# A change to a kernel

A Trainium2 kernel in raw Bass. Each change is traced through the code before it is run; then its result is given, and at the end why.

## The inputs

From the reference program:

~~~python
kernel_name = 'mk_xattn_ffn_d1_seqx_r4_36ae3f'
~~~

The reference program's inputs, by name, type and shape:

~~~text
x: float32 [4, 512, 512]
ctx_512: float32 [4, 512, 128]
L0_xattn_W0: float32 [8, 128, 64]
L0_xattn_a_self0: float32 [8, 64]
L0_xattn_a_neigh0: float32 [8, 64]
L0_xattn_b0: float32 [8, 64]
L0_xattn_W1: float32 [8, 512, 64]
L0_xattn_a_self1: float32 [8, 64]
L0_xattn_a_neigh1: float32 [8, 64]
L0_xattn_b1: float32 [8, 64]
L0_ffn_w_gating: float32 [2, 512, 2048]
L0_ffn_w_linear: float32 [2048, 512]
~~~

## The kernel

This version passes the check below. Parts that the changes do not touch are left out, as marked.

~~~python
from contextlib import ExitStack
import concourse.bass as bass
from concourse import mybir
P = 128
F32 = mybir.dt.float32
BF16 = mybir.dt.bfloat16
FP8 = mybir.dt.float8e4
U32 = mybir.dt.uint32
I32 = mybir.dt.int32
RADD = bass.bass_isa.ReduceOp.add
RMAX = bass.bass_isa.ReduceOp.max
ALU = mybir.AluOpType
ACT = mybir.ActivationFunctionType
AX = mybir.AxisListType
LRELU_ALPHA = 0.2
MASK_VAL = -1e10
LN_EPS = 1e-5
# ... lines 18 to 23 left out
    def add(self, k=1):
        self.n += k
        return self.base + self.n
def dense_program(nc, T):
    x, ctx_in, out = T["x"], T["ctx"], T["out"]
    B, N, D = x.shape
    FI = ctx_in.shape[2]
    H, _, O = T["W0"].shape
    HID = T["wg"].shape[2]
    NT = N // P
    KD = D // P
    HB = HID // P
    assert H * O == D and FI == P and N == 512 and D == 512
    with ExitStack() as st:
        def sb(name, shape, dt=F32):
            return st.enter_context(nc.sbuf_tensor("d_" + name, shape, dt))
        def ps(name, shape, dt=F32):
            return st.enter_context(nc.psum_tensor("d_" + name, shape, dt))
        def sem(name):
            return st.enter_context(nc.semaphore("d_" + name))
        ident = sb("ident", [P, P])
        ident_b = sb("ident_b", [P, P], BF16)
        ones8 = sb("ones8", [H, P])
        W = [sb("W0", [P, 1, D]), sb("W1", [P, KD, D])]
# ... lines 48 to 50 left out
        w_gating = sb("w_gating", [P, 2 * KD, HID], BF16)
        w_linear = sb("w_linear", [P, HB, D], BF16)
        x_t = sb("x_t", [P, NT, D])
        ctx_t = sb("ctx_t", [P, NT, FI])
# ... lines 55 to 76 left out
        gate16 = sb("gate16", [P, N], BF16)
        gelu16 = sb("gelu16", [P, N], BF16)
        up16 = sb("up16", [P, N], BF16)
        act16 = sb("act16", [P, N], BF16)
        acts = sb("acts", [P, HB, N], BF16)
# ... lines 82 to 120 left out
        gate16_ready = sem("gate16_ready")
        gelu_ready = sem("gelu_ready")
        acts_ready = sem("acts_ready")
        fvec = sem("fvec")
        down_ready = sem("down_ready")
        out_ready = sem("out_ready")
        STAGES = 2 * KD + HB // KD
        stage = work[:, :, :].rearrange("p a b -> p (a b)")
# ... lines 129 to 265 left out
        def _(dve):
# ... lines 267 to 277 left out
                    def step(ins):
                        ins.then_inc(vec, 1)
                        dve.wait_ge(vec, count.add())
# ... lines 281 to 285 left out
            with dve.Fori(0, B) as b:
                count = Count(b * VEC_N + 3 * STAGES)
                def step(ins):
                    ins.then_inc(vec, 1)
                    dve.wait_ge(vec, count.add())
                def spacer():
                    V.memset(stat[:, 7:8], 0.0)
                def moments(src, n):
                    for t in range(NT):
                        last = V.bn_stats(bn6[:, t, :], src[:, t, :])
                    step(last)
                    spacer()
                    for t in range(NT):
                        last = V.bn_aggr(mv[:, t, :], bn6[:, t, :])
                    step(last)
                    V.tensor_scalar(std[:, :], mv[:, :, 1], LN_EPS, None, ALU.add).then_inc(var_ready, 1)
                    dve.wait_ge(std_ready, b * 2 + n)
                    step(V.reciprocal(rstd[:, :], std[:, :]))
# ... lines 304 to 311 left out
                for l in range(2):
# ... lines 313 to 323 left out
                    V.tensor_copy(attn_nT[:, :], ps_bc[0:H, :]).then_inc(vec, 1)
                    attn_nT_written = count.add()
                    with dve.Fori(0, H) as h:
                        j = b * (2 * H) + h + l * H
                        hcount = Count(j * HVEC_N)
                        def hstep(ins):
                            ins.then_inc(hvec, 1)
                            dve.wait_ge(hvec, hcount.add())
                        dve.wait_ge(vec, attn_nT_written)
                        V.tensor_scalar(attn_nT1[:, :], attn_nT[:, :], ident[0:H, bass.ds(h, 1)], None,
                                        ALU.mult).then_inc(row_picked, 1)
                        dve.wait_ge(row_spread, j + 1)
                        for t in range(NT):
# ... lines 337 to 342 left out
                            V.tensor_scalar(stat[:, 0:1], stat[:, 2:3], -1.0, None, ALU.mult).then_inc(max_ready, 1)
# ... lines 344 to 350 left out
                    for t in range(NT):
                        last = V.tensor_tensor(gat[:, t, :], gat[:, t, :], bias[:, l, :], ALU.add)
# ... lines 353 to 355 left out
                    last = V.scalar_tensor_tensor(out=gat[:, :, :], in0=work[:, :, :], scalar=-1.0, in1=gat[:, :, :],
                                                  op0=ALU.add, op1=ALU.max)
                    if l == 0:
                        last.then_inc(hidden_ready, 1)
# ... lines 360 to 365 left out
                for t in range(NT):
                    last = V.tensor_scalar(xq8[:, t, :], x_t[:, t, :], mv[:, t, 0:1], rstd[:, t:t + 1],
# ... lines 368 to 371 left out
                with dve.Fori(0, HB) as hb:
                    f = b * HB + hb
                    fcount = Count(f * FVEC_N)
                    def fstep(ins):
                        ins.then_inc(fvec, 1)
                        dve.wait_ge(fvec, fcount.add())
                    dve.wait_ge(gate_ready, b * HB + hb + 1)
                    V.tensor_copy(gate16[:, :], ps_big[:, 0, :]).then_inc(gate16_ready, 1)
                    fstep(V.tensor_copy(up16[:, :], ps_big[:, 1, :]))
                    dve.wait_ge(gelu_ready, f + 1)
                    fstep(V.tensor_tensor(act16[:, :], gelu16[:, :], up16[:, :], ALU.mult))
                    quantise(acts[:, bass.ds(hb, 1), :], act16[:, :], e1[:, :], e2[:, :], fstep).then_inc(acts_ready, 1)
                    fstep(V.tensor_copy(stat[:, 5:6], mv[:, 0, 0:1]))
                    assert fcount.n == FVEC_N
                dve.wait_ge(down_ready, b + 1)
                dve.wait_ge(stored, b * 16)
                for t in range(NT):
                    step(V.tensor_copy(y16[:, :], ps_big[:, t, :]))
                    ins = V.tensor_tensor(out_t[:, t, :], x_t[:, t, :], y16[:, :], ALU.add)
                    if t < NT - 1:
                        step(ins)
                ins.then_inc(out_ready, 1)
                assert count.n == VEC_N
def fast_program(nc, T, bad_flag):
    x, ctx_in, out = T["x"], T["ctx"], T["out"]
    B, N, D = x.shape
    FI = ctx_in.shape[2]
    H, _, O = T["W0"].shape
    HID = T["wg"].shape[2]
    NT, KD, HB = N // P, D // P, HID // P
# ... lines 402 to 407 stand in the diff
        def sem(name):
            return st.enter_context(nc.semaphore("f_" + name))
        ident = sb("ident", [P, P])
        ident_b = sb("ident_b", [P, P], BF16)
        ones = sb("ones", [P, 1])
        x_t = sb("x_t", [P, B * NT, D])
        top8 = sb("top8", [P, B * NT, 8])
# ... lines 415 to 421 stand in the diff
        bias0 = sb("bias0", [P, KD])
        bias1 = sb("bias1", [P, D])
        h_T = sb("h_T", [P, 2, KD, N])
# ... lines 425 to 430 stand in the diff
        std0 = sb("std0", [P, B * NT])
        bn1 = sb("bn1", [P, B * NT, 6])
        mv1 = sb("mv1", [P, B * NT, 2])
        var1 = sb("var1", [P, B * NT])
        std1 = sb("std1", [P, B * NT])
        rstd1 = sb("rstd1", [P, B * NT])
        xq8 = sb("xq8", [P, NT, D], FP8)
# ... lines 438 to 458 stand in the diff
        row = sb("row", [P, 4, B * NT])
# ... lines 460 to 470 stand in the diff
        bias_loaded = sem("bias_loaded")
        late_loaded = sem("late_loaded")
        stage_loaded = [sem(f"stage_loaded{i}") for i in range(RING)]
        consts_zero = sem("consts_zero")
        ident_ready = sem("ident_ready")
        vec = sem("vec")
        src1_ready = sem("src1_ready")
# ... lines 478 to 485 stand in the diff
        std0_ready = sem("std0_ready")
        var_ready = sem("var_ready")
# ... lines 488 to 542 stand in the diff
                    ins = sp.dma_start(stage[:, i % RING, :].rearrange("p (k n) -> p k n", k=KD), wl_dram[i - 2 * KD])
                ins.then_inc(stage_loaded[i % RING], 16)
            for l in range(2):
                for s, name in enumerate(("as", "an")):
                    sp.dma_start(a_vec[:, s, l, :],
# ... lines 548 to 554 stand in the diff
        def _(pool):
            G = nc.gpsimd
            G.memset(ones[:, :], 1.0).then_inc(consts_zero, 1)
            G.memset(ident[:, :], 0.0).then_inc(consts_zero, 1)
            pool.wait_ge(consts_zero, 2)
            G.affine_select(out=ident[:, :], in_=ident[:, :], compare_op=ALU.not_equal, fill=1.0,
# ... lines 561 to 635 stand in the diff
                            mm = pe.matmul(dst[:, :], h_T[:, b % 2, k, t * P:(t + 1) * P], W1[:, k, :],
                                           start=(k == 0), stop=(k == KD - 1))
                        mm.then_inc(ready, 1)
                elif kind == "X":
                    pe.wait_ge(xqb_ready, b + 1)
                    for k in range(KD):
                        dst, ready = take((step, k))
                        for t in range(NT):
                            mm = pe.transpose(dst[:, :].bitcast(BF16)[:, t * P:(t + 1) * P],
# ... lines 645 to 713 stand in the diff
                    act.wait_ge(var0_ready, 1)
                    S.activation(std0[:, :], var0[:, :], ACT.Sqrt).then_inc(std0_ready, 1)
                act.wait_ge(var_ready, b + 1)
                S.activation(std1[:, b * NT:(b + 1) * NT], var1[:, b * NT:(b + 1) * NT], ACT.Sqrt).then_inc(std_ready, 1)
            def widen(b):
# ... lines 719 to 725 stand in the diff
                    for k in range(KD):
                        exp_part((step, k), bias0[:, k:k + 1])
# ... lines 728 to 751 stand in the diff
            count = Count(0)
            done = {}
            def did(name, ins):
                ins.then_inc(vec, 1)
                done[name] = count.add()
            def after(*names):
                dve.wait_ge(vec, max(done[n] for n in names))
# ... lines 759 to 781 stand in the diff
                        tile = (f"D{b}", s)
                        n = ELU[tile]
                        dve.wait_ge(exp_ready, n + 1)
# ... lines 785 to 802 stand in the diff
                        did(("min", n), V.tensor_scalar(e[:, n % DE, :], e[:, n % DE, :], 1.0, -1.0, ALU.min, ALU.add))
                    if 2 <= s < NT + 2:
# ... lines 805 to 821 stand in the diff
                    ins = V.bn_aggr(mv1[:, t, :], bn1[:, t, :])
                step(ins)
                V.tensor_scalar(var1[:, b * NT:(b + 1) * NT], mv1[:, b * NT:(b + 1) * NT, 1], LN_EPS, None,
                                ALU.add).then_inc(var_ready, 1)
            def normalise(b):
                dve.wait_ge(std_ready, b + 1)
                step(V.reciprocal(rstd1[:, b * NT:(b + 1) * NT], std1[:, b * NT:(b + 1) * NT]))
                if b:
                    dve.wait_ge(xqb_ready, b)
                for t in range(NT):
                    i = b * NT + t
                    ins = V.tensor_scalar(xq8[:, t, :], x_t[:, i, :], mv1[:, i, 0:1], rstd1[:, i:i + 1],
# ... lines 834 to 864 stand in the diff
                dve.wait_ge(bounds_reduced, 3)
                dve.wait_ge(std0_ready, 1)
                s = [small[:, 8 * i:8 * i + 1] for i in range(8)]
                step(V.tensor_reduce(small[:, 2:4], bound_all[:, :, 0, :], AX.X, ALU.max))
                step(V.tensor_tensor(s[1], small[:, 2:3], small[:, 3:4], ALU.add))
                step(V.tensor_reduce(row[:, 0:1, :].rearrange("p a (s h) -> p (a s) h", s=2),
# ... lines 871 to 877 stand in the diff
                step(V.scalar_tensor_tensor(out=s[6], in0=s[2], scalar=s[4], in1=s[5], op0=ALU.mult, op1=ALU.add))
                step(V.tensor_scalar(s[7], s[6], 2.0 * 1.01, 200.0 + ROUNDING, ALU.mult, ALU.add))
                step(V.reciprocal(row[:, 0, :], std0[:, :]))
                step(V.tensor_tensor(row[:, 1, :], top8[:, :, 0], top8[:, :, 1], ALU.subtract))
                step(V.tensor_tensor(row[:, 1, :], row[:, 1, :], row[:, 0, :], ALU.mult))
                step(V.tensor_tensor(row[:, 2, :], top8[:, :, 0], mv0[:, :, 0], ALU.subtract))
                step(V.tensor_tensor(row[:, 2, :], row[:, 2, :], row[:, 0, :], ALU.mult))
                step(V.tensor_scalar(row[:, 2, :], row[:, 2, :], ROUNDING, s[7], ALU.mult, ALU.add))
                step(V.tensor_scalar(row[:, 1, :], row[:, 1, :], -0.999 * MASK_VAL, None, ALU.mult))
# ... lines 887 to 903 stand in the diff
        bad_flag = st.enter_context(nc.sbuf_tensor("bad_flag", [P, 2], I32))
        fast_program(nc, T, bad_flag)
        redo = nc.values_load(bad_flag[0:1, 0:1], min_val=0, max_val=1)
# ... lines 907 to 915 left out
def kernel(**inputs):
# ... lines 917 to 922 left out
    for short, name in _INS.items():
        a = _np.ascontiguousarray(inputs[name])
        arrays[f"in_{name}_dram"] = a
        T[short] = nc.dram_tensor(f"in_{name}_dram", a.shape, _mybir.dt.from_np(a.dtype), kind="ExternalInput").ap()
    T["out"] = nc.dram_tensor("out_dram", inputs["x"].shape, _mybir.dt.float32, kind="ExternalOutput").ap()
# ... lines 928 to 930 left out
~~~

## The check

Each version is built for the chip and then run in the instruction-level simulator with its race detector on. The run must end, and the outputs must be finite and agree with the reference within bounds. A version can fail by a data race, a semaphore race, a deadlock, NaN or inf, wrong values, a read of memory that it has not written, or a refusal by the build. The simulator fills memory that was never written with NaN and refuses most reads of bytes that still belong to an earlier tile. The race detector takes semaphore waits and drains, with what follows from them, as order. Queue order serves between TensorE's matmuls and transposes, except in the row-tile case below; on another engine it does not order a compute instruction's write after an earlier compute instruction's read, whatever the distance. It also counts as data races, when nothing orders them, two engines on one PSUM bank and 32-partition quadrant, reads included; two matmuls from different row tiles of one tiling mode into one bank and quadrant; and two Pool instructions in which different Q7 cores both read or both write the same 16 partitions, the cores being counted from each operand's start partition. A wait on an engine's compute instruction covers its earlier compute instructions. Most reads of SBUF or PSUM bytes last written under another tensor's name are refused, padding included.

## Change 1, to the kernel above

~~~diff
--- before.py
+++ after.py
@@ -402,6 +402,7 @@
     NP = 2 * KD + HB // KD
     RING = 3
     DE = 4
+    BANKS = 4
     with ExitStack() as st:
         def sb(name, shape, dt=F32):
             return st.enter_context(nc.sbuf_tensor("f_" + name, shape, dt))
@@ -415,7 +416,7 @@
         at8 = sb("at8", [P, B * NT, 8], U32)
         src1 = sb("src1", [P, B * NT], U32)
         src2 = sb("src2", [P, B * NT], U32)
-        ctx_g = sb("ctx_g", [P, B * NT, FI])
+        ctx_t = sb("ctx_t", [P, B * NT, FI])
         ctx_T = sb("ctx_T", [P, 2, N])
         W0 = sb("W0", [P, D])
         W1 = sb("W1", [P, KD, D])
@@ -425,6 +426,7 @@
         y = sb("y", [P, DE, N])
         e = sb("e", [P, DE, N])
         g = sb("g", [P, DE, N])
+        g_src = sb("g_src", [P, NT, N])
         bn0 = sb("bn0", [P, B * NT, 6])
         mv0 = sb("mv0", [P, B * NT, 2])
         var0 = sb("var0", [P, B * NT])
@@ -438,21 +440,24 @@
         xqb = sb("xqb", [P, NT, D], BF16)
         x_T = sb("x_T", [P, 2, KD, N], BF16)
         stage = sb("stage", [P, RING, HID])
-        square = sb("square", [P, HID], BF16)
         w_gating = sb("w_gating", [P, 2 * KD, HID], FP8)
         w_linear = sb("w_linear", [P, HB, D], FP8)
-        gelu = sb("gelu", [P, 2, N], BF16)
+        gate16 = sb("gate16", [P, 2, N], BF16)
+        gelu16 = sb("gelu16", [P, 2, N], BF16)
+        up16 = sb("up16", [P, 3, N], BF16)
+        act16 = sb("act16", [P, 2, N], BF16)
         acts = sb("acts", [P, 2, HB, N], FP8)
         a_vec = sb("a_vec", [P, 2, 2, D])
-        prod = sb("prod", [P, 1 + KD, D])
         score_w = sb("score_w", [P, 2, 1 + KD, H])
-        w0_abs = sb("w0_abs", [P, D])
-        ctx_all = prod[:, :, :].rearrange("p a b -> p (a b)")[:, 0:NT * B * FI]
+        spare = stage[:, :, :].rearrange("p a b -> p (a b)")
+        prod = spare[:, 0:(1 + KD) * D].rearrange("p (c d) -> p c d", d=D)
+        w0_abs = spare[:, (1 + KD) * D:(2 + KD) * D]
+        w0_sum = spare[:, (2 + KD) * D:(3 + KD) * D]
+        square = spare[:, (3 + KD) * D:(3 + KD) * D + HID // 2].bitcast(BF16)
         w_sumsq = sb("w_sumsq", [P, NP])
         out_sum = sb("out_sum", [P, B * NT])
         bound = sb("bound", [P, 2 * (1 + KD) * H])
         bound_all = sb("bound_all", [P, 2, 1 + KD, H])
-        w0_sum = sb("w0_sum", [P, D])
         peak = sb("peak", [P, 2])
         peak_all = sb("peak_all", [P, 2])
         small = sb("small", [P, 64])
@@ -460,11 +465,11 @@
         ok = sb("ok", [P, 2 * B * NT + NP])
         ok_min = sb("ok_min", [P, 1])
         bad = sb("bad", [P, 1])
-        gat_ps = [st.enter_context(nc.psum_tensor(f"f_gat{i}", [P, 512], F32)) for i in range(2)]
+        bank_ps = [st.enter_context(nc.psum_tensor(f"f_bank{i}", [P, 512], F32)) for i in range(BANKS)]
         gate_ps = [st.enter_context(nc.psum_tensor(f"f_gate{i}", [P, 512], F32)) for i in range(2)]
         up_ps = [st.enter_context(nc.psum_tensor(f"f_up{i}", [P, 512], F32)) for i in range(2)]
-        down_ps = [st.enter_context(nc.psum_tensor(f"f_down{i}", [P, 512], F32)) for i in range(2)]
-        src_table = nc.dram_tensor("f_src_table", [B * N, 1], U32).ap()
+        src_table = [nc.dram_tensor(f"f_src_table{b}", [N, 1], U32).ap() for b in range(B)]
+        g_table = [nc.dram_tensor(f"f_g_table{b}", [N, D], F32).ap() for b in range(B)]
         x_loaded = [sem(f"x_loaded{b}") for b in range(B)]
         W0_loaded = sem("W0_loaded")
         W1_loaded = sem("W1_loaded")
@@ -478,8 +483,11 @@
         table_written = [sem(f"table_written{b}") for b in range(B)]
         src2_loaded = [sem(f"src2_loaded{b}") for b in range(B)]
         ctx_loaded = [sem(f"ctx_loaded{b}") for b in range(B)]
-        gat_ready = [sem(f"gat_ready{i}") for i in range(2)]
-        gat_free = [sem(f"gat_free{i}") for i in range(2)]
+        g_written = [sem(f"g_written{i}") for i in range(DE)]
+        g_gathered = [sem(f"g_gathered{b}") for b in range(B)]
+        g_used = sem("g_used")
+        filled = [sem(f"filled{i}") for i in range(BANKS)]
+        drained = [sem(f"drained{i}") for i in range(BANKS)]
         exp_ready = sem("exp_ready")
         elu_done = sem("elu_done")
         var0_ready = sem("var0_ready")
@@ -488,55 +496,73 @@
         std_ready = sem("std_ready")
         xq_ready = sem("xq_ready")
         xqb_ready = sem("xqb_ready")
-        w_cast = sem("w_cast")
+        w_cast = {engine: sem(f"w_cast_{engine}") for engine in ("act", "dve", "pool")}
         w_squared = sem("w_squared")
         gate_up_ready = sem("gate_up_ready")
+        gate16_ready = sem("gate16_ready")
         gelu_ready = sem("gelu_ready")
+        up16_ready = sem("up16_ready")
+        act16_ready = sem("act16_ready")
         act_ready = sem("act_ready")
-        down_ready = sem("down_ready")
-        out_ready = sem("out_ready")
         stored = sem("stored")
         prod_ready = sem("prod_ready")
         prod_used = sem("prod_used")
-        ctx_all_loaded = sem("ctx_all_loaded")
         bound_ready = sem("bound_ready")
         bounds_reduced = sem("bounds_reduced")
         bad_ready = sem("bad_ready")
         bad_summed = sem("bad_summed")
         flag_ready = sem("flag_ready")
-        PLAN = ["C0", "C1", "D0", "D1", "E0", "C2", "D2", "E1", "X0", "C3", "D3", "U0", "E2", "X1",
-                "N0", "U1", "E3", "X2", "N1", "U2", "X3", "N2", "U3", "N3"]
-        tiles = [(s, i) for s in PLAN if s[0] in "CDEX" for i in range({"C": 1, "D": KD, "E": NT, "X": KD}[s[0]])]
-        GAT = {tile: (n % 2, n // 2 + 1) for n, tile in enumerate(tiles)}
+        PLAN = ["C0", "D0", "C1", "D1", "E0", "C2", "D2", "E1", "C3", "D3", "E2", "X0", "U0", "E3", "X1",
+                "U1", "N0", "X2", "U2", "N1", "X3", "U3", "N2", "N3"]
+        tiles = [(s, i) for s in PLAN if s[0] != "U" for i in range({"C": 1, "D": KD, "E": NT, "X": KD, "N": NT}[s[0]])]
+        BANK = {tile: (n % BANKS, n // BANKS + 1) for n, tile in enumerate(tiles)}
         ELU_TILES = [t for t in tiles if t[0][0] in "DE"]
         ELU = {tile: n for n, tile in enumerate(ELU_TILES)}
         E_COUNT = {tile: n + 1 for n, tile in enumerate(t for t in tiles if t[0][0] == "E")}
-        ACT_PLAN = ["C0", "C1", "D0", "W", "D1", "W", "E0", "S0", "C2", "D2", "W", "Q0", "E1", "S1", "X0", "C3", "D3",
-                    "W", "Q1", "U0", "E2", "S2", "X1", "Q2", "U1", "E3", "S3", "X2", "Q3", "U2", "X3", "U3"]
-        DVE_PLAN = ["D0", "D1", "E0", "D2", "L0", "E1", "D3", "L1", "U0", "E2", "N0", "L2", "U1", "F0", "E3", "N1", "L3",
-                    "U2", "N2", "G0", "U3", "N3"]
+        ACT_PLAN = ["C0", "D0", "C1", "D1", "E0", "K0", "K1", "C2", "D2", "E1", "K3", "K4", "C3", "D3", "S0", "E2",
+                    "K6", "K7", "Q0", "S1", "X0", "Q1", "U0", "S2", "E3", "X1", "Q2", "U1", "S3", "W0", "W1", "W2", "W3",
+                    "X2", "Q3", "U2", "W4", "W5", "W6", "W7", "X3", "U3", "W8", "W9", "W10", "W11"]
+        DVE_PLAN = [("D0",), ("D1",), ("E0", "A0", "A1", "A2", "A3", "B0"), ("D2",),
+                    ("E1", "A4", "A5", "A6", "A7", "K2", "B1"), ("D3",), ("R0",), ("L0",),
+                    ("E2", "A8", "A9", "A10", "A11", "K5", "B2"), ("R1",), ("L1",), ("U0",), ("R2",), ("L2",),
+                    ("E3", "A12", "A13", "A14", "A15", "B3"), ("U1",), ("N0", "R3"), ("L3",), ("U2",),
+                    ("N1", "F0", "F1", "F2"), ("U3",), ("N2", "G0"), ("N3",)]
+        CASTER = {i: "pool" if i >= 2 * KD else "dve" if i in (2, 5) else "act" for i in range(NP)}
+        E_ORDER = [s for s in PLAN if s[0] == "E"]
+        def wait_cast(engine, i):
+            engine.wait_ge(w_cast[CASTER[i]], sum(CASTER[j] == CASTER[i] for j in range(i + 1)))
+        def cast_into(i):
+            return w_gating[:, i, :] if i < 2 * KD else \
+                w_linear[:, (i - 2 * KD) * KD:(i - 2 * KD + 1) * KD, :].rearrange("p a b -> p (a b)")
         block = st.enter_context(nc.Block())
         @block.sync
         def _(sp):
-            sp.dma_start(x_t[:, 0:NT, :], x[0].rearrange("(t p) d -> p t d", p=P)).then_inc(x_loaded[0], 16)
-            sp.dma_start(x_t[:, NT:2 * NT, :], x[1].rearrange("(t p) d -> p t d", p=P)).then_inc(x_loaded[1], 16)
+            def load_ctx(b):
+                sp.dma_start(ctx_t[:, b * NT:(b + 1) * NT, :],
+                             ctx_in[b].rearrange("(t p) f -> p t f", p=P)).then_inc(ctx_loaded[b], 16)
+            def load_x(b):
+                sp.dma_start(x_t[:, b * NT:(b + 1) * NT, :],
+                             x[b].rearrange("(t p) d -> p t d", p=P)).then_inc(x_loaded[b], 16)
+            load_ctx(0)
             sp.dma_start(W0[:, :].rearrange("p (h o) -> p h o", h=H),
                          T["W0"].rearrange("h f o -> f h o")).then_inc(W0_loaded, 16)
-            for b in range(2, B):
-                sp.dma_start(x_t[:, b * NT:(b + 1) * NT, :],
-                             x[b].rearrange("(t p) d -> p t d", p=P)).then_inc(x_loaded[b], 16)
             sp.dma_start(bias0[:, :], T["b0"].rearrange("h o -> (h o)").rearrange("(k p) -> p k", p=P),
                          allow_slow_non_contiguous=True).then_inc(bias_loaded, 16)
             sp.dma_start(bias1[:, :], T["b1"].rearrange("h o -> (h o)").partition_broadcast(P)).then_inc(bias_loaded, 16)
+            load_ctx(1)
             for k in range(KD):
                 sp.dma_start(W1[:, k, :].rearrange("p (h o) -> p h o", h=H),
                              T["W1"][:, k * P:(k + 1) * P, :].rearrange("h f o -> f h o")).then_inc(W1_loaded, 16)
+            load_x(0)
+            for b in range(2, B):
+                load_ctx(b)
             wg_dram = T["wg"].rearrange("g (k p) n -> (g k) p n", p=P)
             wl_dram = T["wl"].rearrange("(c k p) n -> c p k n", p=P, k=KD)
             for i in range(NP):
                 if i >= RING:
-                    sp.wait_ge(w_cast, i - RING + 1)
-                    sp.wait_ge(w_squared, i - RING + 1)
+                    wait_cast(sp, i - RING)
+                if i in (1, 3, 7):
+                    load_x({1: 1, 3: 2, 7: 3}[i])
                 if i < 2 * KD:
                     ins = sp.dma_start(stage[:, i % RING, :], wg_dram[i])
                 else:
@@ -548,7 +574,8 @@
                                  T[f"{name}{l}"].rearrange("h o -> (h o)").partition_broadcast(P)).then_inc(late_loaded, 16)
             for b in range(B):
                 for t in range(NT):
-                    sp.wait_ge(out_ready, b * NT + t + 1)
+                    bank, n = BANK[(f"N{b}", t)]
+                    sp.wait_ge(drained[bank], n)
                     sp.dma_start(out[b, t * P:(t + 1) * P, :], x_t[:, b * NT + t, :]).then_inc(stored, 16)
             sp.wait_ge(stored, 16 * B * NT)
         @block.gpsimd
@@ -561,75 +588,82 @@
                             base=0, pattern=[[-1, P]], channel_multiplier=1).then_inc(ident_ready, 1)
             pool.wait_ge(ident_ready, 1)
             G.tensor_copy(ident_b[:, :], ident[:, :]).then_inc(ident_ready, 1)
-            ctx_rows = ctx_in.rearrange("b n f -> (b n) f")
+            def write(b):
+                for t in range(NT):
+                    n = E_COUNT[(f"E{b}", t)]
+                    pool.wait_ge(elu_done, n)
+                    i = ELU[(f"E{b}", t)] % DE
+                    pool.dma_start(g_table[b][t * P:(t + 1) * P, :], g[:, i, :]).then_inc(g_written[i], 16)
             def compose(b):
+                pool.wait_ge(src1_ready, b + 1)
+                pool.dma_start(src_table[b].rearrange("(t p) o -> p (t o)", p=P),
+                               src1[:, b * NT:(b + 1) * NT], allow_slow_non_contiguous=True).then_inc(table_written[b], 16)
                 pool.wait_ge(table_written[b], 16)
                 for t in range(b * NT, (b + 1) * NT):
-                    G.indirect_dma_start(src2[:, t:t + 1], None, src_table,
+                    G.indirect_dma_start(src2[:, t:t + 1], None, src_table[b],
                                          bass.IndirectOffsetOnAxis(ap=src1[:, t:t + 1], axis=0)).then_inc(src2_loaded[b], 16)
             def gather(b):
                 pool.wait_ge(src2_loaded[b], 16 * NT)
-                for t in range(b * NT, (b + 1) * NT):
-                    G.indirect_dma_start(ctx_g[:, t, :], None, ctx_rows,
-                                         bass.IndirectOffsetOnAxis(ap=src2[:, t:t + 1], axis=0)).then_inc(ctx_loaded[b], 16)
+                for t in range(NT):
+                    pool.wait_ge(g_written[ELU[(f"E{b}", t)] % DE], 16 * (b + 1))
+                if b:
+                    pool.wait_ge(g_used, b * NT)
+                for t in range(NT):
+                    G.indirect_dma_start(g_src[:, t, :], None, g_table[b],
+                                         bass.IndirectOffsetOnAxis(ap=src2[:, b * NT + t:b * NT + t + 1], axis=0)).then_inc(g_gathered[b], 16)
             def cast(i):
                 pool.wait_ge(stage_loaded[i % RING], 16 * (i // RING + 1))
-                dst = w_gating[:, i, :] if i < 2 * KD else \
-                    w_linear[:, (i - 2 * KD) * KD:(i - 2 * KD + 1) * KD, :].rearrange("p a b -> p (a b)")
-                G.tensor_copy(dst, stage[:, i % RING, :], saturate=False).then_inc(w_cast, 1)
-            compose(0)
-            compose(1)
-            gather(0)
-            gather(1)
-            compose(2)
-            compose(3)
-            gather(2)
-            gather(3)
+                G.tensor_copy(cast_into(i), stage[:, i % RING, :], saturate=False).then_inc(w_cast["pool"], 1)
+            for b in range(B):
+                if b == B - 1:
+                    for i in range(2 * KD, NP):
+                        cast(i)
+                write(b)
+                compose(b)
+                gather(b)
+            pool.wait_ge(late_loaded, 16 * 4)
             for i in range(NP):
-                cast(i)
-            pool.wait_ge(late_loaded, 16 * 4)
+                wait_cast(pool, i)
             for s in range(2):
                 if s:
                     pool.wait_ge(prod_used, s)
                 for c in range(1 + KD):
                     w = W0[:, :] if c == 0 else W1[:, c - 1, :]
                     G.tensor_tensor(prod[:, c, :], w, a_vec[:, s, min(c, 1), :], ALU.mult).then_inc(prod_ready, 1)
-            pool.wait_ge(prod_used, 2)
-            pool.dma_start(ctx_all.rearrange("p (t f) -> p t f", f=FI),
-                           ctx_rows.rearrange("(t p) f -> p t f", p=P)).then_inc(ctx_all_loaded, 16)
             pool.wait_ge(bound_ready, 3)
             G.partition_all_reduce(bound_all[:, :, :, :].rearrange("p s c h -> p (s c h)"), bound[:, :], P, RADD).then_inc(bounds_reduced, 1)
-            G.partition_all_reduce(w0_sum[:, :], w0_abs[:, :], P, RADD).then_inc(bounds_reduced, 1)
+            G.partition_all_reduce(w0_sum, w0_abs, P, RADD).then_inc(bounds_reduced, 1)
             G.partition_all_reduce(peak_all[:, :], peak[:, :], P, RMAX).then_inc(bounds_reduced, 1)
         @block.tensor
         def _(pe):
             def take(tile):
-                bank, n = GAT[tile]
+                bank, n = BANK[tile]
                 if n > 1:
-                    pe.wait_ge(gat_free[bank], n - 1)
-                return gat_ps[bank], gat_ready[bank]
+                    pe.wait_ge(drained[bank], n - 1)
+                return bank_ps[bank], filled[bank]
+            def wait_drained(*of):
+                for tile in of:
+                    bank, n = BANK[tile]
+                    pe.wait_ge(drained[bank], n)
             pe.wait_ge(ident_ready, 2)
             for step in PLAN:
                 kind, b = step[0], int(step[1])
                 if kind == "C":
-                    pe.wait_ge(ctx_loaded[b], 16 * NT)
+                    pe.wait_ge(ctx_loaded[b], 16)
                     dst, ready = take((step, 0))
                     for t in range(NT):
-                        mm = pe.transpose(dst[:, t * P:(t + 1) * P], ctx_g[:, b * NT + t, :], ident[:, :])
+                        mm = pe.transpose(dst[:, t * P:(t + 1) * P], ctx_t[:, b * NT + t, :], ident[:, :])
                     mm.then_inc(ready, 1)
                 elif kind == "D":
                     pe.wait_ge(W0_loaded, 16)
-                    bank, n = GAT[(f"C{b}", 0)]
-                    pe.wait_ge(gat_free[bank], n)
+                    wait_drained((f"C{b}", 0))
                     for k in range(KD):
                         dst, ready = take((step, k))
                         pe.matmul(dst[:, :], W0[:, k * P:(k + 1) * P], ctx_T[:, b % 2, :],
                                   start=True, stop=True).then_inc(ready, 1)
                 elif kind == "E":
                     pe.wait_ge(W1_loaded, 16 * KD)
-                    for k in range(KD - 2, KD):
-                        bank, n = GAT[(f"D{b}", k)]
-                        pe.wait_ge(gat_free[bank], n)
+                    wait_drained(*((f"D{b}", k) for k in range(KD)))
                     for t in range(NT):
                         dst, ready = take((step, t))
                         for k in range(KD):
@@ -645,69 +679,65 @@
                                               xqb[:, t, k * P:(k + 1) * P], ident_b[:, :])
                         mm.then_inc(ready, 1)
                 elif kind == "U":
-                    for k in range(KD - 2, KD):
-                        bank, n = GAT[(f"X{b}", k)]
-                        pe.wait_ge(gat_free[bank], n)
-                    pe.wait_ge(w_cast, 2 * KD)
+                    wait_drained(*((f"X{b}", k) for k in range(KD)))
+                    for i in range(2 * KD):
+                        if b == 0:
+                            wait_cast(pe, i)
                     for hb in range(HB):
                         i = b * HB + hb
                         if i >= 2:
-                            pe.wait_ge(act_ready, i - 1)
+                            pe.wait_ge(gate16_ready, i - 1)
+                            pe.wait_ge(up16_ready, i - 1)
                         for dst, first in ((gate_ps[i % 2], 0), (up_ps[i % 2], KD)):
                             for k in range(KD):
                                 mm = pe.matmul(dst[:, :], w_gating[:, first + k, hb * P:(hb + 1) * P],
                                                x_T[:, b % 2, k, :], start=(k == 0), stop=(k == KD - 1))
                         mm.then_inc(gate_up_ready, 1)
                 else:
-                    pe.wait_ge(w_cast, NP)
+                    wait_cast(pe, NP - 1)
                     pe.wait_ge(act_ready, HB * (b + 1))
                     for t in range(NT):
-                        i = b * NT + t
-                        if i >= 2:
-                            pe.wait_ge(out_ready, i - 1)
+                        dst, ready = take((step, t))
                         for k in range(HB):
-                            mm = pe.matmul(down_ps[i % 2][:, :], acts[:, b % 2, k, t * P:(t + 1) * P], w_linear[:, k, :],
+                            mm = pe.matmul(dst[:, :], acts[:, b % 2, k, t * P:(t + 1) * P], w_linear[:, k, :],
                                            start=(k == 0), stop=(k == HB - 1))
-                        mm.then_inc(down_ready, 1)
+                        mm.then_inc(ready, 1)
             pe.wait_ge(bad_ready, 1)
-            pe.matmul(gat_ps[0][0:1, 0:1], bad[:, 0:1], ones[:, 0:1], start=True, stop=True).then_inc(bad_summed, 1)
+            pe.matmul(gate_ps[0][0:1, 0:1], bad[:, 0:1], ones[:, 0:1], start=True, stop=True).then_inc(bad_summed, 1)
         @block.scalar
         def _(act):
             S = nc.scalar
             def full(tile):
-                bank, n = GAT[tile]
-                act.wait_ge(gat_ready[bank], n)
-                return gat_ps[bank], gat_free[bank]
-            squares = iter(range(NP))
-            def square_next():
-                i = next(squares, None)
-                if i is not None:
-                    if i:
-                        act.wait_ge(w_squared, i)
-                    act.wait_ge(stage_loaded[i % RING], 16 * (i // RING + 1))
-                    S.activation(square[:, :], stage[:, i % RING, :], ACT.Square,
-                                 accum_out=w_sumsq[:, i:i + 1]).then_inc(w_squared, 1)
+                bank, n = BANK[tile]
+                act.wait_ge(filled[bank], n)
+                return bank_ps[bank], drained[bank]
+            def cast(i):
+                act.wait_ge(stage_loaded[i % RING], 16 * (i // RING + 1))
+                S.activation(cast_into(i), stage[:, i % RING, :], ACT.Copy, saturate=False).then_inc(w_cast["act"], 1)
+            def square_piece(i):
+                if i:
+                    act.wait_ge(w_squared, i)
+                else:
+                    for j in range(NP):
+                        wait_cast(act, j)
+                S.activation(square, cast_into(i), ACT.Square, accum_out=w_sumsq[:, i:i + 1]).then_inc(w_squared, 1)
             def c_part(b):
                 src, free = full((f"C{b}", 0))
                 S.copy(ctx_T[:, b % 2, :], src[:, :]).then_inc(free, 1)
-            for b in range(B):
-                act.wait_ge(src1_ready, b + 1)
-                act.dma_start(src_table[b * N:(b + 1) * N, :].rearrange("(t p) o -> p (t o)", p=P),
-                              src1[:, b * NT:(b + 1) * NT], allow_slow_non_contiguous=True).then_inc(table_written[b], 16)
             act.wait_ge(bias_loaded, 32)
             def exp_part(tile, bias_ap=None):
                 n = ELU[tile]
                 if n >= DE:
                     last = ELU_TILES[n - DE]
                     if last[0][0] == "D":
-                        act.wait_ge(gat_free[GAT[last][0]], GAT[last][1])
+                        act.wait_ge(drained[BANK[last][0]], BANK[last][1])
                     else:
                         act.wait_ge(elu_done, E_COUNT[last])
                 if bias_ap is not None:
                     src, _ = full(tile)
                     S.activation(e[:, n % DE, :], src[:, :], ACT.Exp, bias=bias_ap).then_inc(exp_ready, 1)
                 else:
-                    act.wait_ge(gat_free[GAT[tile][0]], GAT[tile][1])
+                    act.wait_ge(drained[BANK[tile][0]], BANK[tile][1])
                     S.activation(e[:, n % DE, :], y[:, n % DE, :], ACT.Exp).then_inc(exp_ready, 1)
             def sqrt_part(b):
                 if b == B - 1:
@@ -719,7 +749,7 @@
                 act.wait_ge(xq_ready, b + 1)
                 S.copy(xqb[:, :, :], xq8[:, :, :]).then_inc(xqb_ready, 1)
             for step in ACT_PLAN:
-                kind, b = step[0], int(step[1:] or 0)
+                kind, b = step[0], int(step[1:])
                 if kind == "C":
                     c_part(b)
                 elif kind == "D":
@@ -728,24 +758,32 @@
                 elif kind == "E":
                     for t in range(NT):
                         exp_part((step, t))
-                        square_next()
                 elif kind == "S":
                     sqrt_part(b)
                 elif kind == "Q":
                     widen(b)
+                elif kind == "K":
+                    cast(b)
                 elif kind == "W":
-                    square_next()
+                    square_piece(b)
                 elif kind == "X":
                     for k in range(KD):
                         src, free = full((step, k))
                         S.copy(x_T[:, b % 2, k, :], src[:, :].bitcast(BF16)[:, 0:N]).then_inc(free, 1)
                 else:
-                    for hb in range(HB):
-                        i = b * HB + hb
-                        act.wait_ge(gate_up_ready, i + 1)
-                        if i >= 2:
-                            act.wait_ge(act_ready, i - 1)
-                        S.activation(gelu[:, i % 2, :], gate_ps[i % 2][:, :], ACT.Gelu_apprx_tanh).then_inc(gelu_ready, 1)
+                    for hb in range(HB + 1):
+                        if hb < HB:
+                            i = b * HB + hb
+                            act.wait_ge(gate_up_ready, i + 1)
+                            if i >= 2:
+                                act.wait_ge(gelu_ready, i - 1)
+                            S.copy(gate16[:, i % 2, :], gate_ps[i % 2][:, :]).then_inc(gate16_ready, 1)
+                        if hb >= 1:
+                            i = b * HB + hb - 1
+                            act.wait_ge(gate16_ready, i + 1)
+                            if i >= 2:
+                                act.wait_ge(act16_ready, i - 1)
+                            S.activation(gelu16[:, i % 2, :], gate16[:, i % 2, :], ACT.Gelu_apprx_tanh).then_inc(gelu_ready, 1)
         @block.vector
         def _(dve):
             V = nc.vector
@@ -759,23 +797,27 @@
             def step(ins):
                 did("step", ins)
                 after("step")
-            for b in range(B):
+            def largest(t):
+                b = t // NT
                 dve.wait_ge(x_loaded[b], 16)
+                step(V.max(top8[:, t, :], x_t[:, t, :]))
+                ins = V.max_index(at8[:, t, :], top8[:, t, :], x_t[:, t, :])
+                if t % NT == NT - 1:
+                    step(ins)
+                    V.tensor_scalar(src1[:, b * NT:(b + 1) * NT], at8[:, b * NT:(b + 1) * NT, 0], float(N - 1), None,
+                                    ALU.min).then_inc(src1_ready, 1)
+            def moments(b):
                 for t in range(b * NT, (b + 1) * NT):
-                    did(("max", t), V.max(top8[:, t, :], x_t[:, t, :]))
+                    ins = V.bn_stats(bn0[:, t, :], x_t[:, t, :])
+                step(ins)
                 for t in range(b * NT, (b + 1) * NT):
-                    after(("max", t))
-                    ins = V.max_index(at8[:, t, :], top8[:, t, :], x_t[:, t, :])
-                step(ins)
-                V.tensor_scalar(src1[:, b * NT:(b + 1) * NT], at8[:, b * NT:(b + 1) * NT, 0], float(b * N),
-                                float(b * N + N - 1), ALU.add, ALU.min).then_inc(src1_ready, 1)
-            for t in range(B * NT):
-                ins = V.bn_stats(bn0[:, t, :], x_t[:, t, :])
-            step(ins)
-            for t in range(B * NT):
-                ins = V.bn_aggr(mv0[:, t, :], bn0[:, t, :])
-            step(ins)
-            V.tensor_scalar(var0[:, :], mv0[:, :, 1], LN_EPS, None, ALU.add).then_inc(var0_ready, 1)
+                    ins = V.bn_aggr(mv0[:, t, :], bn0[:, t, :])
+                if b == B - 1:
+                    step(ins)
+                    V.tensor_scalar(var0[:, :], mv0[:, :, 1], LN_EPS, None, ALU.add).then_inc(var0_ready, 1)
+            def cast(i):
+                dve.wait_ge(stage_loaded[i % RING], 16 * (i // RING + 1))
+                V.tensor_copy(cast_into(i), stage[:, i % RING, :], saturate=False).then_inc(w_cast["dve"], 1)
             def layer0(b):
                 for s in range(KD + 1):
                     if s < KD:
@@ -785,18 +827,18 @@
                         did(("min", n), V.tensor_scalar(e[:, n % DE, :], e[:, n % DE, :], 1.0, -1.0, ALU.min, ALU.add))
                     if s >= 1:
                         tile = (f"D{b}", s - 1)
-                        n, (bank, _) = ELU[tile], GAT[tile]
+                        n, (bank, _) = ELU[tile], BANK[tile]
                         after(("min", n))
-                        V.scalar_tensor_tensor(out=h_T[:, b % 2, s - 1, :], in0=gat_ps[bank][:, :],
+                        V.scalar_tensor_tensor(out=h_T[:, b % 2, s - 1, :], in0=bank_ps[bank][:, :],
                                                scalar=bias0[:, s - 1:s], in1=e[:, n % DE, :],
-                                               op0=ALU.add, op1=ALU.max).then_inc(gat_free[bank], 1)
-            def layer1(b):
-                for s in range(NT + 4):
+                                               op0=ALU.add, op1=ALU.max).then_inc(drained[bank], 1)
+            def layer1(b, fill):
+                for s in range(max(NT + 2, len(fill))):
                     if s < NT:
                         tile = (f"E{b}", s)
-                        n, (bank, count_) = ELU[tile], GAT[tile]
-                        dve.wait_ge(gat_ready[bank], count_)
-                        V.tensor_tensor(y[:, n % DE, :], gat_ps[bank][:, :], bias1[:, :], ALU.add).then_inc(gat_free[bank], 1)
+                        n, (bank, taken) = ELU[tile], BANK[tile]
+                        dve.wait_ge(filled[bank], taken)
+                        V.tensor_tensor(y[:, n % DE, :], bank_ps[bank][:, :], bias1[:, :], ALU.add).then_inc(drained[bank], 1)
                     if 1 <= s < NT + 1:
                         n = ELU[(f"E{b}", s - 1)]
                         dve.wait_ge(exp_ready, n + 1)
@@ -805,17 +847,22 @@
                         tile = (f"E{b}", s - 2)
                         n = ELU[tile]
                         after(("min", n))
-                        dve.wait_ge(gat_free[GAT[tile][0]], GAT[tile][1])
+                        dve.wait_ge(drained[BANK[tile][0]], BANK[tile][1])
+                        if b:
+                            dve.wait_ge(g_written[n % DE], 16 * b)
                         V.scalar_tensor_tensor(out=g[:, n % DE, :], in0=y[:, n % DE, :], scalar=0.0,
                                                in1=e[:, n % DE, :], op0=ALU.max, op1=ALU.add).then_inc(elu_done, 1)
-                    if 3 <= s < NT + 3:
-                        tile = (f"E{b}", s - 3)
-                        n, t = ELU[tile], b * NT + s - 3
-                        dve.wait_ge(elu_done, E_COUNT[tile])
-                        did(("x", t), V.tensor_tensor(x_t[:, t, :], x_t[:, t, :], g[:, n % DE, :], ALU.add))
-                    if s >= 4:
-                        t = b * NT + s - 4
-                        after(("x", t))
+                    if s < len(fill):
+                        run(fill[s])
+            def residual(b):
+                dve.wait_ge(g_gathered[b], 16 * NT)
+                for s in range(NT + 1):
+                    if s < NT:
+                        t = b * NT + s
+                        V.tensor_tensor(x_t[:, t, :], x_t[:, t, :], g_src[:, s, :], ALU.add).then_inc(g_used, 1)
+                    if s >= 1:
+                        t = b * NT + s - 1
+                        dve.wait_ge(g_used, t + 1)
                         did(("bn", t), V.bn_stats(bn1[:, t, :], x_t[:, t, :]))
                 after(("bn", b * NT + NT - 1))
                 for t in range(b * NT, (b + 1) * NT):
@@ -834,31 +881,50 @@
                                           ALU.subtract, ALU.mult, saturate=False)
                 ins.then_inc(xq_ready, 1)
             def activations(b):
-                for hb in range(HB):
-                    i = b * HB + hb
-                    dve.wait_ge(gelu_ready, i + 1)
-                    V.tensor_tensor(acts[:, b % 2, hb, :], up_ps[i % 2][:, :], gelu[:, i % 2, :], ALU.mult,
-                                    saturate=False).then_inc(act_ready, 1)
-            def output(b):
-                for t in range(b * NT, (b + 1) * NT):
-                    dve.wait_ge(down_ready, t + 1)
-                    V.scalar_tensor_tensor(out=x_t[:, t, :], in0=down_ps[t % 2][:, :], scalar=1.0, in1=x_t[:, t, :],
-                                           op0=ALU.mult, op1=ALU.add, accum_out=out_sum[:, t:t + 1]).then_inc(out_ready, 1)
-            def score_weights():
-                for s in range(2):
-                    dve.wait_ge(prod_ready, (1 + KD) * (s + 1))
-                    for c in range(1 + KD):
-                        ins = V.tensor_reduce(score_w[:, s, c, :], prod[:, c, :].rearrange("p (h o) -> p h o", h=H),
-                                              AX.X, ALU.add)
-                    ins.then_inc(prod_used, 1)
+                for s in range(HB + 2):
+                    if s < HB:
+                        i = b * HB + s
+                        dve.wait_ge(gate_up_ready, i + 1)
+                        if i >= 3:
+                            dve.wait_ge(act16_ready, i - 2)
+                        V.tensor_copy(up16[:, i % 3, :], up_ps[i % 2][:, :]).then_inc(up16_ready, 1)
+                    if 1 <= s < HB + 1:
+                        i = b * HB + s - 1
+                        dve.wait_ge(gelu_ready, i + 1)
+                        dve.wait_ge(up16_ready, i + 1)
+                        if i >= 2:
+                            dve.wait_ge(act_ready, i - 1)
+                        V.tensor_tensor(act16[:, i % 2, :], up16[:, i % 3, :], gelu16[:, i % 2, :],
+                                        ALU.mult).then_inc(act16_ready, 1)
+                    if s >= 2:
+                        i = b * HB + s - 2
+                        dve.wait_ge(act16_ready, i + 1)
+                        V.tensor_copy(acts[:, b % 2, s - 2, :], act16[:, i % 2, :], saturate=False).then_inc(act_ready, 1)
+            out_count = {}
+            def output(b, fill):
+                for s in range(NT):
+                    t = b * NT + s
+                    bank, taken = BANK[(f"N{b}", s)]
+                    dve.wait_ge(filled[bank], taken)
+                    V.scalar_tensor_tensor(out=x_t[:, t, :], in0=bank_ps[bank][:, :], scalar=1.0, in1=x_t[:, t, :],
+                                           op0=ALU.mult, op1=ALU.add, accum_out=out_sum[:, t:t + 1]).then_inc(drained[bank], 1)
+                    if s < len(fill):
+                        run(fill[s])
+            def score_weights(s):
+                dve.wait_ge(prod_ready, (1 + KD) * (s + 1))
+                for c in range(1 + KD):
+                    ins = V.tensor_reduce(score_w[:, s, c, :], prod[:, c, :].rearrange("p (h o) -> p h o", h=H),
+                                          AX.X, ALU.add)
+                ins.then_inc(prod_used, 1)
+            def peaks():
                 dve.wait_ge(prod_used, 2)
                 flat = score_w[:, :, :, :].rearrange("p s c h -> p (s c h)")
                 V.scalar_tensor_tensor(out=bound[:, :], in0=flat, scalar=-1.0, in1=flat,
                                        op0=ALU.mult, op1=ALU.max).then_inc(bound_ready, 1)
-                V.scalar_tensor_tensor(out=w0_abs[:, :], in0=W0[:, :], scalar=-1.0, in1=W0[:, :],
+                V.scalar_tensor_tensor(out=w0_abs, in0=W0[:, :], scalar=-1.0, in1=W0[:, :],
                                        op0=ALU.mult, op1=ALU.max).then_inc(bound_ready, 1)
-                dve.wait_ge(ctx_all_loaded, 16)
-                V.tensor_reduce(peak[:, 0:1], ctx_all, AX.X, ALU.max, apply_absolute_value=True)
+                V.tensor_reduce(peak[:, 0:1], ctx_t[:, :, :].rearrange("p t f -> p (t f)"), AX.X, ALU.max,
+                                apply_absolute_value=True)
                 V.tensor_reduce(peak[:, 1:2], bias0[:, :], AX.X, ALU.max, apply_absolute_value=True).then_inc(bound_ready, 1)
             def check_rows():
                 rows = B * NT
@@ -871,7 +937,7 @@
                                      bound_all[:, :, 1:, :].rearrange("p s c h -> p s h c"), AX.X, ALU.add))
                 step(V.tensor_reduce(small[:, 4:6], row[:, 0:1, :].rearrange("p a (s h) -> p (a s) h", s=2), AX.X, ALU.max))
                 step(V.tensor_tensor(s[2], small[:, 4:5], small[:, 5:6], ALU.add))
-                step(V.tensor_reduce(s[3], w0_sum[:, :], AX.X, ALU.max))
+                step(V.tensor_reduce(s[3], w0_sum, AX.X, ALU.max))
                 step(V.tensor_scalar(s[4], s[3], peak_all[:, 0:1], peak_all[:, 1:2], ALU.mult, ALU.add))
                 step(V.tensor_scalar(s[4], s[4], 1.0, None, ALU.max))
                 step(V.tensor_tensor(s[5], s[1], peak_all[:, 0:1], ALU.mult))
@@ -887,17 +953,41 @@
                 step(V.tensor_tensor(ok[:, 0:rows], row[:, 1, :], row[:, 2, :], ALU.is_gt))
                 dve.wait_ge(w_squared, NP)
                 step(V.tensor_scalar(ok[:, rows:rows + NP], w_sumsq[:, :], 0.99 * 240.0 ** 2, None, ALU.is_lt))
-            for name in DVE_PLAN:
-                kind, b = name[0], int(name[1])
-                {"D": layer0, "E": layer1, "L": normalise, "U": activations, "N": output,
-                 "F": lambda _: score_weights(), "G": lambda _: check_rows()}[kind](b)
-            dve.wait_ge(out_ready, B * NT)
+            def run(name, fill=()):
+                kind, b = name[0], int(name[1:])
+                if kind == "A":
+                    largest(b)
+                elif kind == "B":
+                    moments(b)
+                elif kind == "K":
+                    cast(b)
+                elif kind == "D":
+                    layer0(b)
+                elif kind == "E":
+                    layer1(b, fill)
+                elif kind == "R":
+                    residual(b)
+                elif kind == "L":
+                    normalise(b)
+                elif kind == "U":
+                    activations(b)
+                elif kind == "N":
+                    output(b, fill)
+                elif kind == "F":
+                    score_weights(b) if b < 2 else peaks()
+                else:
+                    check_rows()
+            for name, *fill in DVE_PLAN:
+                run(name, fill)
+            for s in range(NT):
+                bank, taken = BANK[(f"N{B - 1}", s)]
+                dve.wait_ge(drained[bank], taken)
             step(V.tensor_tensor(row[:, 3, :], out_sum[:, :], out_sum[:, :], ALU.subtract))
             step(V.tensor_scalar(ok[:, B * NT + NP:], row[:, 3, :], 0.0, None, ALU.is_equal))
             step(V.tensor_reduce(ok_min[:, :], ok[:, :], AX.X, ALU.min))
             V.tensor_scalar(bad[:, :], ok_min[:, :], -1.0, 1.0, ALU.mult, ALU.add).then_inc(bad_ready, 1)
             dve.wait_ge(bad_summed, 1)
-            V.tensor_scalar(bad_flag[0:1, 0:1], gat_ps[0][0:1, 0:1], 1.0, None, ALU.min).then_inc(flag_ready, 1)
+            V.tensor_scalar(bad_flag[0:1, 0:1], gate_ps[0][0:1, 0:1], 1.0, None, ALU.min).then_inc(flag_ready, 1)
             dve.wait_ge(flag_ready, 1)
 def program(nc, T):
     with ExitStack() as st:
~~~

### Trace

1. Hunks, in order.
- `BANKS = 4`; `ctx_g` becomes `ctx_t`; `g_src` [P,4,512] is added.
- `gelu` becomes `gate16`, `gelu16`, `up16` (3 slots) and `act16`. `prod`, `w0_abs`, `w0_sum`, `square` become views of `stage`.
- PSUM: `bank_ps` ×4 replaces `gat_ps` and `down_ps`. DRAM tables are per batch, with `g_table` new.
- Semaphores: `filled`/`drained` per bank, `g_written`, `g_gathered`, `g_used`, three `w_cast`, `gate16_ready`, `up16_ready`, `act16_ready`.
- New plans, `CASTER`, SP load order, and Pool write/compose/gather.
- PE `take`/`wait_drained`; ACT casts and squares; DVE fills, `residual` and a three-stage `activations`; the final flag uses `gate_ps[0]`.

2. Space. The layout of `stage` gives HID = KD·D = 2048, HB = 16, NP = 12. Removed: prod 10240, w0_abs 2048, w0_sum 2048, square 4096, gelu 2048 = 20480 bytes. Added: g_src 8192 and 2048+2048+3072+2048 = 9216, total 17408. SBUF use falls by 3072 bytes. PSUM is 4+2+2 = 8 banks, exactly what there is.

3. Views of `stage` (6144 words). prod 0–2560, w0_abs 2560–3072, w0_sum 3072–3584, square 3584–4608 (1024 words = 2048 bf16). They are disjoint and share one tensor name. Could a late load or cast still use them? Pool runs `for i in range(NP): wait_cast(pool, i)` before prod, ACT does the same before square 0, and DVE writes w0_abs after `prod_used` 2, which follows prod. Every cast waited for its load, so no load remains in flight.

4. Ring. `wait_cast(sp, i - RING)`: load 3 waits act≥1, 4 act≥2, 5 dve≥1, 6 act≥3, 7 act≥4, 8 dve≥2, 9 act≥5, 10 act≥6, 11 pool≥1. ACT_PLAN has K0,1,3,4,6,7 in that order; DVE has K2, K5; Pool has 8–11. Removing the `w_squared` wait is matched because squares now read `cast_into(i)`. Two loads never share a slot semaphore in flight, since cast i-3 waited for load i-3.

5. Banks. Tiles number C0:0, D0:1–4, C1:5, D1:6–9, E0:10–13, C2:14, D2:15–18, E1:19–22, C3:23, D3:24–27, E2:28–31, X0:32–35, E3:36–39, X1:40–43, N0:44–47, X2:48–51, N1:52–55, X3:56–59, N2:60–63, N3:64–67. Tile 14 is bank 2, use 4, and waits `drained[2]`≥3, which E0's tile 10 gives. ACT and DVE both increment `drained`. Could a wrong increment meet a wait? Increment n+1 needs fill n+1, which PE issues only after `drained`≥n. The sequence is one chain. A D bank is read by ACT Exp and then by DVE after `exp_ready`, so there is no bank conflict.

6. Double buffers. ctx_T[0] is rewritten at C2 after ACT saw all D0 fills; C3 follows D1. h_T[0] is rewritten at D2 after DVE saw E0's four fills; D3 follows E1. xqb: Q1, Q2, Q3 follow ACT X0, X1, X2. x_T: X2 follows U0, X3 follows U1. acts: U2 follows N0's fills, U3 follows N1's.

7. `layer1`. DVE's wait on `elu_done` is gone. Can E1's y[0] write overtake E0's last read of y? Between them DVE runs D2, whose `after(("min", n))` waits on later DVE instructions and so covers the earlier reads. Before E2 stand D3, R0 and L0; before E3, R1 through L2; all have waits. ACT's y reads are covered by `exp_ready`. e: E tiles are waited through `elu_done`, D tiles through `drained`. g: ELU starts 8, 16, 24, 28 are all multiples of 4, so slot = t. The rewrite waits `g_written[t]`≥16b, after the earlier store.

8. Gathering after the layers. The former code gathered ctx rows by src2 and then applied row-wise layers; now the layers run on all rows and g rows are gathered. Those commute. Indices lose the b·N offset together with the tables becoming per-batch, and `min` N-1 bounds them. Gather b waits all four `g_written` at 16(b+1) and src2 at 64. Its reuse of g_src waits `g_used` 4b. The Trainium skill says DMA order on a queue does not order the data, but the full increment does; each dependent DMA here has such a wait.

9. x_t. max and bn_stats read batch b, then residual overwrites it. `largest` steps the fourth max_index and `moments` steps the last bn_stats, both before R(b); those waits cover all earlier reads. A12–A15 and B3 sit in E3, before R3. residual→bn_stats waits `g_used` t+1. `normalise` reads x_t, then `xq_ready` passes through ACT and PE to the N fill, ordering the output write.

10. `activations`. i=0: copy into up16 slot 0. i=3 waits act16≥1, so act16 of i=0 has read it. i=30: PE waits gate16≥29 and up16≥29, so bank i-2 is free. i=63: act16 waits gelu 64, up16 64, act≥62; by that slot 62 acts have been issued. gate16 i waits gelu≥i-1, gelu16 i waits act16≥i-1. ACT issues gate copy i before gelu i-1; PE needs only i-2's copies, so the loop advances.

11. Cycles across engines. DVE R0 needs Pool gather 0, which needs A3 and E0, both done. ACT S0 needs R0; DVE L0 needs S0; ACT Q0 needs L0. DVE E2 follows and needs g_written 32: Pool write(1) needs gather(0) issued and E1's `elu_done`. Gather(1) needs g_used 4 from R0. K5 needs load 5, hence K2, in E1. PE U0 needs casts 0–7: ACT K7 precedes ACT U0, K5 precedes DVE U0. R2 needs g_used 8 from R1.

12. Late part. Pool casts 8–11 follow gather(2). PE N0 needs pool≥4, satisfied without N0. ACT S3 waits R3, which runs after DVE's first N0 output; PE N0 needs X1 drained and act≥16, both before S3. R3's gather needs g_used 12 from R2. PE X2 needs xqb 3 from Q2, before S3. F0–F2 need only Pool and the late loads. G0 waits w_squared 12; ACT's W8–W11 follow U3, which DVE finished before N2.

13. Moved first reads. DVE reads ctx_t in `peaks`: PE waited `ctx_loaded[b]`, and DVE follows PE fills. Pool reads W0/W1 after `elu_done`, itself after the PE weight waits. bias1 is reached through ACT's `bias_loaded` 32 and `exp_ready`. gate_ps[0]'s last ACT read precedes act_ready 64, waited by PE in N3.

14. Operands. Every fp32 or bf16 to fp8 write is in SBUF; Pool touches no PSUM; each stt reads one PSUM tensor. Squares now sum fp8 values against the same limit, so an overflowed cast still fails `is_lt`. `saturate=False` on `S.activation` is a new keyword there; its signature is not shown, a small residual risk. The extra bf16 roundings follow the dense path's gate16, up16 and act16.

15. No fault was found. The riskiest access is the unguarded y rewrite in `layer1`, closed by the `after(("min", n))` of the intervening D2 and the waits before the later E steps; next is the stage overlay, closed by `wait_cast` over all twelve pieces. The forecast is that the version passes.

Verdict before the run: it passes the check (chance of passing: 83 in 100).

### Result

The version passed the check.

## Why change 1 passed

A near version failed with a data race:

~~~text
RaceCondition: Single-core race (core 0)
WRITE(f_stage) without proper synchronization with prior op READ(f_stage) which is Pool instruction #50, but this WRITE is only synchronized with Pool instructions through #49.
Prior Instruction I-260 :  PL TensorCopy wait:S[f_stage_loaded0]>=64 out=[dt.float8e4@f_w_linear_set+2048:[[8192, 128], [1, 2048]]] in=[dt.float32@f_stage_set:[[6144, 128], [1, 2048]]]  update:S[f_w_cast_pool]++1
Current Instruction I-307 :  PL TensorTensor wait:S[f_late_loaded]>=64 out=[dt.float32@f_stage_set:[[6144, 128], [1, 512]]] in=[dt.float32@f_W0_set:[[512, 128], [1, 512]], dt.float32@f_a_vec_set:[[2048, 128], [1, 512]]] op=AluOpType.mult  update:S[f_prod_ready]++1
~~~

From that version to this one:

~~~diff
--- before.py
+++ after.py
@@ -623,4 +623,6 @@
                 gather(b)
             pool.wait_ge(late_loaded, 16 * 4)
+            for i in range(NP):
+                wait_cast(pool, i)
             for s in range(2):
                 if s:
~~~

The easiest place to break is the overlay that makes `prod` a view of `stage`, bytes the weight casts still read. The rule comes from the check: queue order on an engine other than TensorE does not order a compute instruction's write after an earlier compute instruction's read.

Pool itself runs `cast(i)` for pieces 8 to 11, then writes `prod[:, 0, :]` into slot 0. Its `late_loaded` wait covers little. SP issued load 11 after `wait_cast(sp, i - RING)`, a wait for piece 8, and the late loads followed. So that wait covers Pool casts only through piece 8.

The near version's message fits. I-260 waits `stage_loaded0`>=64 and writes `w_linear`+2048, so it is piece 9, read from slot 0. I-307 is the c = 0 product, writing the first 512 words of the same tensor. The write was synchronized through Pool instruction #49, while the read is #50.

The added loop `wait_cast(pool, i)` over `range(NP)` ends at `w_cast["pool"]`>=4, which also covers pieces 9, 10 and 11. ACT's square has its own wait over all pieces, and `w0_abs` is written after `prod_used` reaches 2, hence after the products.

On a chip. No chip run of this version is shown, and a pass in the simulator leaves that open.

The trace in hindsight. The forecast was right. Step 3 decided it: it quoted `wait_cast(pool, i)` before the products, the line the near version lacks. It did not single out Pool's own reads of pieces 9 to 11, the only casts `late_loaded` leaves uncovered.

Step 14 is false in "each stt reads one PSUM tensor". The one writing `g` reads `y` and `e`, both SBUF, and those writing `bound` and `w0_abs` also read none; the true bound is at most one.

Step 14's doubt about `saturate=False` on `S.activation` is settled: it built and ran. Its statement that an overflowed cast still fails `is_lt` rests on a guess the result does not settle.

To carry over. When scratch tensors become views of a staging ring, check that the first scratch write waits on completion of every read of those bytes, including the same Pool queue's own; a wait on a later load covers only the casts that load waited for.
